# A change to a kernel

A Trainium2 kernel in raw Bass for eight cores. Each change is traced through the code before it is run; then its result is given, and at the end why.

## The inputs

From the reference program:

~~~python
kernel_name = 'mk_adj_preln_d4_adj_r2_3b94be'
~~~

The reference program's inputs, by name, type and shape, before any split over the cores:

~~~text
x: float32 [8, 1024, 128]
adj: int32 [1024, 1024]
L0_gnn_Ws: float32 [128, 64]
L0_gnn_Wt: float32 [128, 64]
L0_gnn_Wc: float32 [128, 128]
L1_gnn_Wq: float32 [128, 128]
L1_gnn_Wk: float32 [128, 128]
L1_gnn_Wv: float32 [128, 128]
L1_gnn_Wo: float32 [128, 128]
L1_gnn_bo: float32 [128]
L2_gnn_W: float32 [128, 128]
L2_gnn_a: float32 [256, 1]
L2_gnn_node_weights: float32 [1024]
L2_gnn_node_bias: float32 [1024]
L2_gnn_ln_gamma: float32 [128]
L2_gnn_ln_beta: float32 [128]
L3_gnn_W: float32 [128, 128]
L3_gnn_a: float32 [256, 1]
~~~

## The kernel

This version passes the check below. Parts that the changes do not touch are left out, as marked.

~~~python
from contextlib import ExitStack
import numpy as np
import concourse.bass as bass
from concourse import mybir
from concourse.alu_op_type import AluOpType as ALU
ACT = mybir.ActivationFunctionType
F32, F16, BF16, I32 = mybir.dt.float32, mybir.dt.float16, mybir.dt.bfloat16, mybir.dt.int32
CORES = 8
P = 128
N = 1024
D = 128
T = N // P
HT = T // 2
HALF = N // 2
HEADS = 4
DH = D // HEADS
# ... lines 17 to 19 left out
ALPHA = 0.2
SPLIT = 64.0
VSCALE = 256.0
SHIFT = 1024.0
PBIAS = float(8 * np.log(2.0))
WK = 3
S2_BANK = 3
ACC_BANK = 5
ACC1_BANK = 7
SPARE_BANK = 5
# ... lines 30 to 47 stand in the diff
        sched.extend(items)
    def s1(layer, u, t, *key_halves):
        return [("S1", layer, u, t, kh) for kh in key_halves]
    put(("LN", 0, 0), ("LN", 0, 1), ("NR", 0, 0), ("T", 0, 0), ("QK", 0, 0, 0), ("QK", 0, 1, 0))
    put(("NR", 0, 1), ("MASK", 0), ("SET1",), ("QL", 0, 0, 0), ("T", 0, 1), ("TURN", 0), ("QK", 0, 1, 1), ("MASK", 1))
    put(*s1(0, 0, 0, 0), ("MASK", 2), *s1(0, 0, 1, 0), ("TURN", 1), *s1(0, 0, 2, 0), ("TURN", 2), ("MASK", 3))
    put(*s1(0, 0, 3, 0), ("TURN", 3), *s1(0, 0, 0, 1), *s1(0, 0, 1, 1), *s1(0, 0, 2, 1), ("V", 0, 0), *s1(0, 0, 3, 1))
    put(("QK", 0, 0, 1), ("QL", 0, 1, 0), ("WARM", 2, 7), ("M", 0, 0), ("QL", 0, 1, 1), ("VL", 0, 0), ("WARM", 4, 7))
# ... lines 56 to 58 left out
    beside = {s: [] for s in range(steps + LAG)}
# ... lines 60 to 69 left out
    for s in range(steps + LAG):
        if s < steps:
            put(("S2", 0, s), ("EXP", 0, s))
        put(*beside[s])
        if 1 <= s <= steps:
            put(("LO", 0, s - 1))
        if s >= LAG:
            put(("AV", 0, s - LAG))
        if s - LAG in (T - 1, 2 * T - 1):
# ... lines 79 to 90 stand in the diff
    waiting += [("M", 1, 2 * HEADS - 1)]
    steps = HT * 2 * HEADS
    half = steps // 2
# ... lines 94 to 100 stand in the diff
            put(("S2", 1, s), ("EXP", 1, s))
        owed += S1_RATE
        rows = []
# ... lines 104 to 110 stand in the diff
        if 1 <= s <= steps:
            put(("LO", 1, s - 1))
        if s >= LAG:
            put(("AV", 1, s - LAG))
        put(*rows)
        if s >= LAG and (s - LAG) % HT == HT - 1:
            put(("OUT", 1, (s - LAG) // HT))
        put(*beside[s])
    put(("WARM", 6), ("G", 2, 0, 0, 0), ("G", 2, 0, 1, 0), ("OT", 1), ("WARM", 3))
    put(("G", 2, 0, 2, 0), ("G", 2, 0, 3, 0), ("WO", 1), ("N2", 0))
    for layer in (2, 3):
        g = [[[("G", layer, hf, t, kh) for t in range(HT)] for kh in range(2)] for hf in range(2)]
# ... lines 123 to 136 stand in the diff
        beside[HT + 2] += [("CB", layer, 1)]
        if layer == 2:
            beside[T + 4] += [("ELU", 0)]
            beside[T + 5] += [("LN", 3, 0)]
            beside[T + 6] += [("NR", 3, 0)]
# ... lines 142 to 148 stand in the diff
                put(("OUT", layer, (s - LAG) // T))
# ... lines 150 to 161 stand in the diff
    return WORK.index(item)
# ... lines 163 to 169 stand in the diff
MASKED = [item for item in SCHEDULE if item[0] == "ZM"]
def nth_masked(layer, s):
    same = [x for x in MASKED if (x[1:] in DVE_MASK) == ((layer, s) in DVE_MASK)]
    return same.index(("ZM", layer, s)) + 1
def acc_place(hf, n):
    if n < 3:
        return (ACC_BANK if hf == 0 else ACC_BANK + 2), n * VW
    return ACC_BANK + 1, hf * VW
def tiles_of(hf):
    return slice(hf * HT, (hf + 1) * HT)
def cols_of(hf):
    return slice(hf * HALF, (hf + 1) * HALF)
def tile_cols(t):
    return slice(t * P, (t + 1) * P)
def build(nc, x, adj, w, out):
    with ExitStack() as ctx:
        def sb(name, shape, dt=F32):
            return ctx.enter_context(nc.sbuf_tensor(name, shape, dt))
        def sem(name):
            return ctx.enter_context(nc.semaphore(name))
        x_sb = sb("x_sb", [P, T, D])
        adj_sb = sb("adj_sb", [P, T, N], I32)
        mask_a = sb("mask_a", [P, T, N], BF16)
        mask_t = sb("mask_t", [P, T, N], BF16)
        ident_f = sb("ident_f", [P, P])
        ident_b = sb("ident_b", [P, P], BF16)
        ident_h = sb("ident_h", [P, P], F16)
# ... lines 197 to 225 left out
        junk_g = sb("junk_g", [P, 2, HALF], BF16)
# ... lines 227 to 230 left out
        p_lo = sb("p_lo", [P, PLACES, 2 * HALF], F16)
        rec = sb("rec", [P, HT])
        raw = hn
        scaled = sb("scaled", [P, HT, D])
        offset = sb("offset", [P, 2, HT])
        v2 = sb("v2", [P, T, VW])
        v3 = sb("v3", [P, T, VW])
        ident_s1 = sb("ident_s1", [P, P])
# ... lines 239 to 246 stand in the diff
        z, zm, p_gat = later(0, 2), later(2, 2), later(4, 2)
        d_all = later(6)
        hp, neg = (later(7)[:, i].rearrange("p (t d) -> p t d", d=D) for i in range(2))
        bank = ctx.enter_context(nc.psum_tensor("bank", [P, 8, HALF], F32))
        x_in = [sem(f"x_in{hf}") for hf in range(2)]
        w_in = [sem(f"w_in{layer}") for layer in range(4)]
        w0_in = {name: sem(f"w0_in_{name}") for name in ("q0", "k0", "v0")}
        adj_in = [sem(f"adj_in{k}") for k in range(T)]
        out_done = sem("out_done")
        idents, blank, rows_set = sem("idents"), sem("blank"), sem("rows_set")
        consts = sem("consts")
        folded, shift_ready = sem("folded"), sem("shift_ready")
        stat_s, var_ready, eps_s, rstd_ready, ln_ready = (
            sem("stat_s"), sem("var_ready"), sem("eps_s"), sem("rstd_ready"), sem("ln_ready"))
        stat2_s, var2_ready, eps2_s, rstd2_ready, offset_ready, n2_ready, scaled_s, v2_ready = (
            sem("stat2_s"), sem("var2_ready"), sem("eps2_s"), sem("rstd2_ready"), sem("offset_ready"), sem("n2_ready"),
            sem("scaled_s"), sem("v2_ready"))
        wk_full = sem("wk_full")
        h_ready = sem("h_ready")
        hi_ready, qk_ready, v_hi, v_lo = sem("hi_ready"), sem("qk_ready"), sem("v_hi"), sem("v_lo")
        raw_ready, v3_ready = sem("raw_ready"), sem("v3_ready")
        st_in = [[[sem(f"st_{name}{h}_{hf}") for hf in range(2)] for h in range(HEADS)] for name in "qk"]
        masked, turned_out = sem("masked"), sem("turned_out")
        s1_done, m_row = sem("s1_done"), sem("m_row")
        s2_full, exp_done = sem("s2_full"), sem("exp_done")
        lo_dve, lo_pool, av_done = sem("lo_dve"), sem("lo_pool"), sem("av_done")
        rec_s, x_out = sem("rec_s"), sem("x_out")
        rec1_s, o_ready, ot_ready, bias_in, wo_out = (
            sem("rec1_s"), sem("o_ready"), sem("ot_ready"), sem("bias_in"), sem("wo_out"))
        gate_s = sem("gate_s")
# ... lines 277 to 283 stand in the diff
                eng.wait_ge(x_in[hf], 16)
            elif layer == 2:
                eng.wait_ge(wo_out, nth("WO", hf))
            else:
                eng.wait_ge(x_out, {1: 0, 3: 2}[layer] + hf + 1)
        def wait_released(eng, kind, *at):
            if kind == "T":
                eng.wait_ge(h_ready, nth(kind, *at))
            elif kind == "QK":
                eng.wait_ge(qk_ready, nth("QL", *at))
            elif kind == "V" and at[0] < 2:
                eng.wait_ge(v_lo, nth("VL", *at))
            elif kind == "V" and at[0] == 2:
                eng.wait_ge(raw_ready, at[1] + 1)
            elif kind == "V":
                eng.wait_ge(v3_ready, at[1] + 1)
            elif kind == "TURN":
                eng.wait_ge(turned_out, nth(kind, *at))
            elif kind == "S1":
                eng.wait_ge(s1_done, nth(kind, *at))
            elif kind == "M":
                eng.wait_ge(m_row, nth(kind, *at))
            elif kind == "OT":
                eng.wait_ge(ot_ready, nth(kind, *at))
            elif kind == "WO":
                eng.wait_ge(wo_out, nth(kind, *at))
            elif kind == "SA":
# ... lines 311 to 316 stand in the diff
                eng.wait_ge(folded, 2)
        def work_bank(*item):
            return bank[:, HELD_BANK[item] if item in HELD_BANK else ROTATED.index(item) % WK]
        def wait_low(eng, layer, s):
            if low_cols(layer, s, True):
                eng.wait_ge(lo_dve, nth_low(layer, s, True))
# ... lines 323 to 329 stand in the diff
            return steps[n][1:] if n >= 0 else None
        def place(layer, s, places):
            return ((2 * T if layer % 2 else 0) + s) % places
        def s2_bank(layer, s):
            return bank[:, S2_BANK + s % 2] if layer == 0 else \
                bank[:, S2_BANK + s % 2 * 2:S2_BANK + s % 2 * 2 + 2]
        block = ctx.enter_context(nc.Block())
        @block.sync
        def _(sp):
# ... lines 339 to 349 left out
            def stack(i, hf, h):
                sp.wait_ge(qk_ready, nth("QL", 1, i, hf))
                high, low, dst = high1[i], low1[i], (st_q, st_k)[i]
                rows = slice(h * DH, (h + 1) * DH)
# ... lines 354 to 375 left out
        def _(pe):
            def take(*item):
                if item not in HELD_BANK:
                    n = ROTATED.index(item)
                    if n >= WK:
                        wait_released(pe, *ROTATED[n - WK])
                return work_bank(*item)
            def transpose_rows(layer, hf):
                bk = take("T", layer, hf)
                for n in range(HT):
                    pe.wait_ge(ln_ready, HT * (nth("NR", layer, hf) - 1) + n + 1)
                    last = pe.transpose(bk[:, tile_cols(n)], hn[:, hf * HT + n], ident_f[:])
                last.then_inc(wk_full, 1)
            def project_qk(layer, i, hf):
# ... lines 390 to 396 left out
                pe.matmul(bk, weight[:], h_t[:, cols_of(hf)], start=True, stop=True).then_inc(wk_full, 1)
            def project_v(layer, hf):
# ... lines 399 to 408 left out
                last.then_inc(wk_full, 1)
            def turn_mask(k):
# ... lines 411 to 414 left out
                last.then_inc(wk_full, 1)
            def query_scores(layer, u, t, kh):
                bk = take("S1", layer, u, t, kh)
                if layer == 0:
                    pe.wait_ge(qk_ready, nth("QL", 0, 0, u))
                    pe.wait_ge(hi_ready, nth("QK", 0, 1, kh))
                    pe.matmul(bk, q_a[:, tile_cols(u * HT + t)], k_a[:, cols_of(kh)], start=True, stop=True)\
                        .then_inc(wk_full, 1)
                else:
                    hf, h = divmod(u, HEADS)
                    if u < 3:
                        pe.wait_ge(hi_ready, max(nth("QK", 1, 0, hf), nth("QK", 1, 1, kh)))
                        rows = slice(h * DH, (h + 1) * DH)
                        q, k = high1[0][rows], high1[1][rows]
                    else:
                        pe.wait_ge(st_in[0][h][hf], 3 * 16)
                        pe.wait_ge(st_in[1][h][kh], 3 * 16)
                        q, k = st_q[h][0:S1_ROW1], st_k[h][0:S1_ROW1]
                    pe.matmul(bk, q[:, tile_cols(hf * HT + t)], k[:, cols_of(kh)], start=True, stop=True)\
                        .then_inc(wk_full, 1)
            def maxima_row(layer, u):
                bk = take("M", layer, u)
                row = S1_ROW0 if layer == 0 else S1_ROW1
                pe.wait_ge(s1_done, max(nth("S1", layer, u, t, 1) for t in range(HT)))
# ... lines 439 to 441 left out
                last.then_inc(wk_full, 1)
            def key_scores(layer, s):
                dst = s2_bank(layer, s)
                if s >= 2:
                    pe.wait_ge(exp_done, nth("EXP", layer, s - 2))
                pe.wait_ge(rows_set, layer + 1)
                if layer == 0:
                    hf, kt = divmod(s, T)
                    pe.wait_ge(qk_ready, max(nth("QL", 0, 1, kh) for kh in range(2)))
                    pe.wait_ge(qk_ready, nth("QL", 0, 0, hf))
                    pe.wait_ge(m_row, nth("M", 0, hf))
# ... lines 453 to 457 left out
                else:
                    u, j = divmod(s, HT)
                    hf, h = divmod(u, HEADS)
                    pe.wait_ge(m_row, nth("M", 1, u))
                    if s == 0:
                        pe.wait_ge(qk_ready, nth("QL", 1, 1, 1))
                    if s == 1:
                        pe.wait_ge(v_lo, nth("VL", 1, 1))
# ... lines 466 to 473 left out
            def weigh_values0(s):
                hf, kt = divmod(s, T)
                pe.wait_ge(v_lo, nth("VL", 0, kt // HT))
                pe.wait_ge(exp_done, nth("EXP", 0, s))
                wait_low(pe, 0, s)
                at = place(0, s, PLACES)
                if s == 0:
                    pe.wait_ge(qk_ready, nth("QL", 0, 0, 1))
                for n in range(HT):
# ... lines 483 to 487 left out
                    pe.matmul(bank[:, bk, col:col + VW], hi, v0[:, kt, 0:VW], start=first, stop=False,
                              skip_group_check=True)
                    pe.matmul(bank[:, bk, col:col + D], hi, v0[:, kt, VW:], start=False, stop=False,
                              skip_group_check=True)
                    last = pe.matmul(bank[:, bk, col:col + VW], lo, v0[:, kt, 0:VW], start=False, stop=(kt == T - 1),
                                     skip_group_check=True)
                last.then_inc(av_done, 1)
            def weigh_values1(s):
                u, j = divmod(s, HT)
                h = u % HEADS
                pe.wait_ge(v_lo, nth("VL", 1, j // 2))
                pe.wait_ge(exp_done, nth("EXP", 1, s))
# ... lines 500 to 507 stand in the diff
                    for n in range(HT):
                        cols = slice(i * HALF + n * P, i * HALF + (n + 1) * P)
                        pe.matmul(bank[:, ACC1_BANK, n * width:(n + 1) * width], p_hi[:, at, cols], v1[:, h, kt],
                                  start=(kt == 0 and n == 0), stop=False, skip_group_check=True)
                        last = pe.matmul(bank[:, ACC1_BANK, n * width:n * width + DH + 1], p_lo[:, at, cols],
                                         v1[:, h, kt, 0:DH + 1], start=False, stop=(kt == T - 1),
                                         skip_group_check=True)
                last.then_inc(av_done, 1)
            def turn_heads(hf):
# ... lines 517 to 520 left out
                last.then_inc(wk_full, 1)
            def project_heads(hf):
                bk = take("WO", hf)
                pe.wait_ge(ot_ready, nth("OT", hf))
# ... lines 525 to 527 left out
                last.then_inc(wk_full, 1)
            def fold_weights():
# ... lines 530 to 536 left out
                pe.matmul(bk[:, D + 2:D + 4], w_sb["vt2"][:], w_s2[:, 0:2], start=False, stop=True,
                          skip_group_check=True).then_inc(wk_full, 1)
            def sum_vectors():
                bk = take("FOLD2")
                pe.wait_ge(folded, 1)
                pe.matmul(bk[:, 0:6], ones_f[:], w_s2[:], start=True, stop=True).then_inc(wk_full, 1)
            def score_columns(layer, hf):
                bk = take("SC", layer, hf)
                pe.wait_ge(folded, 1)
                pe.wait_ge(h_ready, nth("T", layer, hf))
                pair = w_s2[:, 4:6] if layer == 2 else w_s3[:]
                for n in range(HT):
                    last = pe.matmul(bk[:, 2 * n:2 * n + 2], h_t[:, tile_cols(hf * HT + n)], pair, start=(n == 0),
                                     stop=(n == HT - 1), skip_group_check=True)
                last.then_inc(wk_full, 1)
            def spread_s2(layer, hf):
                bk = take("SB", layer, hf)
# ... lines 554 to 560 stand in the diff
                    last = pe.matmul(bk[:, tile_cols(n)], s2_h[:, t:t + 1].to_broadcast([P, P]), ident_h[:],
                                     start=(n == 0), stop=(n == HT - 1), skip_group_check=True)
                last.then_inc(wk_full, 1)
            def spread_s1(layer, hf):
                bk = take("SA", layer, hf)
                pe.wait_ge(sv_ready, nth("SV", layer, hf))
                for n in range(HT):
# ... lines 568 to 573 stand in the diff
                if hf == 1:
                    pe.wait_ge(g_done, nth("G", layer, 1, HT - 1, 0))
                for n in range(HT):
                    last = pe.matmul(bank[:, S2_BANK + hf, tile_cols(n)], c_col[:, hf, n:n + 1].to_broadcast([P, P]),
                                     ident_h[:], start=(n == 0), stop=(n == HT - 1), skip_group_check=True)
                last.then_inc(cb_full, 1)
            def weigh_values(layer, s):
                hf, kt = divmod(s, T)
                if hf == 0:
                    pe.wait_ge(v2_ready if layer == 2 else v3_ready, kt // HT + 1)
                if s == T:
                    pe.wait_ge(g_done, nth("G", layer, 1, HT - 1, 1))
                pe.wait_ge(p_done, nth("EXP", layer, s) - nth("EXP", 2, 0) + 1)
                values = v2 if layer == 2 else v3
                for n in range(HT):
# ... lines 589 to 593 left out
                    bk, col = acc_place(hf, n)
                    first = kt == 0 and n in (0, 3) and not (hf == 1 and n == 3)
                    last = pe.matmul(bank[:, bk, col:col + VW], p_gat[:, s % 4, tile_cols(n)], values[:, kt],
                                     start=first, stop=(kt == T - 1), skip_group_check=True)
                last.then_inc(av_done, 1)
            pe.wait_ge(idents, 1)
            for _ in range(WARM_UP):
                pe.matmul(bank[:, ACC1_BANK, 0:P], ident_b[:], ident_b[:], start=True, stop=True)
# ... lines 602 to 607 stand in the diff
                elif kind == "QK":
                    project_qk(*at)
                elif kind == "V":
                    project_v(*at)
                elif kind == "TURN":
                    turn_mask(*at)
                elif kind == "S1":
                    query_scores(*at)
# ... lines 616 to 631 left out
                    fold_weights()
                elif kind == "FOLD2":
                    sum_vectors()
                elif kind == "SB":
                    spread_s2(*at)
                elif kind == "SA":
                    spread_s1(*at)
                elif kind == "SC":
# ... lines 640 to 647 stand in the diff
                act.wait_ge(wk_full, use_no(*item) + 1)
                return work_bank(*item)
            def negative_rows(layer, hf):
                act.wait_ge(var_ready, nth("LN", layer, hf))
                for n in range(HT):
                    t = hf * HT + n
                    act.activation(hn[:, t], x_sb[:, t], ACT.Identity, bias=mean_var[:, hf, n, 0:1], scale=-1.0)\
                        .then_inc(ln_ready, 1)
            def rectify(layer, hf):
                bk = full("T", layer, hf)
                sign = -1.0 if (layer, hf) in ACT_ROWS else 1.0
                act.activation(h_t[:, cols_of(hf)], bk, ACT.Relu, scale=sign).then_inc(h_ready, 1)
            def high_qk(layer, i, hf):
                bk = full("QK", layer, i, hf)
                dst = (q_a, k_a)[i] if layer == 0 else high1[i]
                act.activation(dst[:, cols_of(hf)], bk, ACT.Copy, scale=SPLIT).then_inc(hi_ready, 1)
            def high_v(layer, hf):
# ... lines 665 to 671 left out
                elif layer == 3:
                    act.wait_ge(rstd_ready, nth("LN", 3, hf))
# ... lines 674 to 681 left out
            def probabilities(layer, s):
# ... lines 683 to 686 left out
                before = previous("EXP", layer, s, PLACES)
                if before is not None:
                    act.wait_ge(av_done, nth("AV", *before))
                flat = src if layer == 0 else src.rearrange("p a b -> p (a b)")
                act.activation(p32[:, at, 0:width], flat, ACT.Exp, scale=scale).then_inc(exp_done, 1)
            def place_maxima(layer, u):
                bk = full("M", layer, u)
                if layer == 0:
                    dst, row = q_b, slice(S1_ROW0, S1_ROW0 + 1)
                    cols = cols_of(u)
                else:
                    dst, row = st_q[u % HEADS], slice(S1_ROW1, S1_ROW1 + 1)
                    cols = cols_of(u // HEADS)
                unit = SPLIT ** 2 * (1.0 if layer == 0 else float(np.sqrt(DH)))
                act.activation(dst[row, cols], bk[row], ACT.Copy, scale=-1.0, bias=PBIAS * unit / SHIFT).then_inc(m_row, 1)
            def gat_probabilities(layer, s):
                hf, kt = divmod(s, T)
                wait_masked(act, layer, s)
                if layer == 3 or s >= 4:
                    act.wait_ge(av_done, nth("AV", *previous("AV", layer, s, 4)))
                act.activation(p_gat[:, s % 4], zm[:, s % 4], ACT.Exp, bias=s_col[:, kt, 1:2]).then_inc(p_done, 1)
# ... lines 708 to 717 left out
            def row_scores(layer, hf):
                bk = full("SA", layer, hf)
                if layer == 3:
                    act.wait_ge(z_done, nth("Z", 2, hf * T + T - 1))
                act.activation(d_all[:, hf], bk, ACT.Copy).then_inc(d_ready, 1)
            def columns(layer, hf):
                act.wait_ge(sv_ready, nth("SV", layer, hf))
                tiles = tiles_of(hf)
                s2 = s_col[:, tiles, 1:2]
                act.activation(s2_fall[:, tiles].unsqueeze(2), s2, ACT.Copy, scale=ALPHA - 1.0).then_inc(sc_ready, 1)
# ... lines 728 to 761 left out
        def _(dve):
            def full(*item):
                dve.wait_ge(wk_full, use_no(*item) + 1)
                return work_bank(*item)
            def norm_stats(layer, hf):
# ... lines 767 to 770 left out
                dve.wait_ge(stat_s, nth("LN", layer, hf))
# ... lines 772 to 774 left out
            def norm_rows(layer, hf):
                if (layer, hf) in ACT_ROWS:
                    return
                if layer < 2:
                    dve.wait_ge(rstd_ready, nth("LN", layer, hf))
                else:
                    dve.wait_ge(var_ready, nth("LN", layer, hf))
                for n in range(HT):
# ... lines 783 to 786 left out
                    else:
                        dve.tensor_scalar(hn[:, t], x_sb[:, t], mean, None, ALU.subtract).then_inc(ln_ready, 1)
# ... lines 789 to 797 left out
            def fold_inputs():
# ... lines 799 to 802 left out
                dve.tensor_scalar(w_sb["v1"][:], w_sb["v1"][:], VSCALE, None, ALU.mult).then_inc(consts, 1)
# ... lines 804 to 809 left out
            def vector_sums():
                dve.tensor_copy(w_s2_sums[:], full("FOLD2")[:, 0:6]).then_inc(folded, 1)
                dve.wait_ge(folded, 2)
                dve.tensor_tensor(s_shift[:], w_sb["shift2"][:].unsqueeze(2).to_broadcast([P, T, 2]),
                                  w_s2_sums[:, 4:6].unsqueeze(1).to_broadcast([P, T, 2]), ALU.mult).then_inc(folded, 1)
            def read_columns(layer, hf):
                cols = full("SC", layer, hf)[:, 0:2 * HT].rearrange("p (t s) -> p t s", s=2)
                tiles = tiles_of(hf)
                if layer == 3:
                    dve.wait_ge(rstd_ready, nth("LN", 3, hf))
# ... lines 820 to 827 left out
                dve.tensor_tensor(s_col[:, tiles], s_part[:], s_shift[:, tiles], ALU.add).then_inc(sc_read, 1)
            def score_values(layer, hf):
# ... lines 830 to 834 left out
                if layer == 2:
                    dve.wait_ge(sc_read, nth("SC", layer, hf))
# ... lines 837 to 840 left out
                    dve.tensor_tensor(s, s, s_part[:], ALU.subtract).then_inc(sv_s, 1)
                    dve.wait_ge(sv_s, 5 * hf + 3)
                    dve.wait_ge(rstd2_ready, hf + 1)
                    dve.tensor_tensor(s, s, each_token(rstd[:, hf]), ALU.mult).then_inc(sv_s, 1)
                    dve.wait_ge(sv_s, 5 * hf + 4)
                    dve.tensor_tensor(s, s, each_score(w_s2_sums[:, 2:4]), ALU.add).then_inc(sv_s, 1)
                    dve.wait_ge(sv_s, 5 * hf + 5)
                else:
                    dve.wait_ge(sc_read, nth("SC", layer, hf))
                dve.tensor_copy(s2_h[:, tiles_of(hf)].unsqueeze(2), s[:, :, 1:2]).then_inc(sv_ready, 1)
# ... lines 851 to 853 left out
            def low_qk(layer, i, hf):
                bk = full("QK", layer, i, hf)
                cols = cols_of(hf)
                dve.wait_ge(hi_ready, nth("QK", layer, i, hf))
                if layer == 1:
                    rest(low1[i][:, cols], bk, SPLIT, high1[i][:, cols]).then_inc(qk_ready, 1)
                elif i == 0:
                    dve.tensor_copy(q_b[0:DK, cols], q_a[0:DK, cols])
                    rest(q_a[DK:P, cols], bk[DK:P], SPLIT, q_a[DK:P, cols]).then_inc(qk_ready, 1)
                else:
                    rest(k_b[0:DK, cols], bk[0:DK], SPLIT, k_a[0:DK, cols]).then_inc(qk_ready, 1)
            def low_v(layer, hf):
                bk = full("V", layer, hf)
                tiles = tiles_of(hf)
                dve.wait_ge(v_hi, nth("V", layer, hf))
# ... lines 869 to 871 left out
                else:
                    dve.tensor_tensor(v1[:, :, tiles, DH + 1:AW - 1].rearrange("p h t d -> p t h d"),
                                      bk.rearrange("p (t h d) -> p t h d", t=HT, h=HEADS),
                                      v1[:, :, tiles, 0:DH].rearrange("p h t d -> p t h d"),
                                      ALU.subtract).then_inc(v_lo, 1)
# ... lines 877 to 886 left out
            def make_mask(k):
                dve.wait_ge(adj_in[k], 16)
                dve.tensor_scalar(mask_a[:, k], adj_sb[:, k], 0.0, -BIG, ALU.is_le, ALU.mult).then_inc(masked, 1)
            def row_maxima(layer, u, t, kh):
# ... lines 891 to 894 left out
                if kh == 0:
                    least, dst = -3.0e38, mx_half[:, layer, u, t:t + 1]
                else:
                    dve.wait_ge(s1_done, nth("S1", layer, u, t, 0))
                    least, dst = mx_half[:, layer, u, t:t + 1], mx[:, layer, u, t:t + 1]
                dve.tensor_tensor_reduce(junk[:, nth("S1", layer, u, t, kh) % WK], bk, mask_a[:, hf * HT + t, cols_of(kh)],
                                         1.0 / SHIFT, least, ALU.add, ALU.max, dst).then_inc(s1_done, 1)
            def low_parts(layer, s):
                dve.wait_ge(exp_done, nth("EXP", layer, s))
# ... lines 904 to 906 left out
            def divide_rows(layer, hf, dst, add):
# ... lines 908 to 910 left out
                bk, _ = acc_place(hf, 0)
                dens = bank[:, bk, 0:3 * VW].rearrange("p (t c) -> p t c", t=3)[:, :, D:VW]
                dve.reciprocal(rec[:, 0:3].unsqueeze(2), dens).then_inc(rec_s, 1)
# ... lines 914 to 919 left out
            def add_rows(layer, hf):
                rows = lambda n: x_sb[:, hf * HT + n]
                divide_rows(layer, hf, rows, rows).then_inc(x_out, 1)
            def head_rows(u):
# ... lines 924 to 930 left out
                dve.tensor_tensor(o_sum[:], sums[:, :, 0, 0:DH], o_sum[:], ALU.add).then_inc(rec1_s, 1)
                if h == 0 and hf == 1:
                    dve.wait_ge(ot_ready, nth("OT", 0))
# ... lines 934 to 936 left out
            def add_heads(hf):
# ... lines 938 to 940 left out
                dve.tensor_tensor(xs, xs, bk.rearrange("p (t d) -> p t d", t=HT), ALU.add).then_inc(wo_out, 1)
            def gat_out(hf):
                divide_rows(2, hf, lambda n: hp[:, n], lambda n: v2[:, hf * HT + n, 0:D]).then_inc(hp_s, 1)
                dve.wait_ge(hp_s, hf + 1)
                xs = x_sb[:, tiles_of(hf)]
                dve.scalar_tensor_tensor(out=xs, in0=hp[:], scalar=0.0, in1=xs, op0=ALU.max, op1=ALU.add)\
                    .then_inc(pos_s, 1)
            def elu(hf):
                xs = x_sb[:, tiles_of(hf)]
                dve.wait_ge(elu_ready, hf + 1)
# ... lines 951 to 976 stand in the diff
                dve.wait_ge(d_ready, nth("SA", layer, hf))
# ... lines 978 to 991 stand in the diff
                if kind == "LN":
                    norm_stats(*at)
                elif kind == "CONST1":
                    fold_inputs()
                elif kind == "FOLD":
                    fold_weights()
                elif kind == "FOLD2":
# ... lines 999 to 1023 left out
                        gat_out(at[1])
                elif kind == "ELU":
                    elu(*at)
                elif kind == "WO":
                    add_heads(*at)
                elif kind == "LN2":
                    value_stats(*at)
                elif kind == "G":
# ... lines 1032 to 1037 stand in the diff
                    masked_exponents(*at)
        @block.gpsimd
        def _(pool):
            def constants():
                for ident in (ident_f, ident_b, ident_h):
                    pool.memset(ident[:], 0.0).then_inc(blank, 1)
                pool.memset(minus_half[:], -0.5).then_inc(blank, 1)
                for k, ident in enumerate((ident_f, ident_b, ident_h)):
# ... lines 1046 to 1053 left out
                pool.memset(v0[:, :, D:VW], VSCALE).then_inc(rows_set, 1)
            def constants1():
                pool.wait_ge(rows_set, 1)
                pool.wait_ge(ln_ready, HT * nth("NR", 0, 1))
# ... lines 1058 to 1069 left out
                pool.memset(v3[:, :, D:VW], 1.0).then_inc(rows_set, 1)
            def inverse_root(layer, hf):
                pool.wait_ge(var_ready, nth("LN", layer, hf))
                pool.tensor_scalar(var_eps[:, hf], mean_var[:, hf, :, 1], EPS, None, ALU.add).then_inc(eps_s, 1)
                pool.wait_ge(eps_s, nth("LN", layer, hf))
                pool.tensor_tensor(rstd[:, hf], var_eps[:, hf], minus_half[:], ALU.pow).then_inc(rstd_ready, 1)
                if layer == 2:
                    pool.wait_ge(folded, 1)
                    pool.wait_ge(rstd_ready, nth("LN", 2, hf))
                    pool.tensor_tensor(gate[:, tiles_of(hf)], gate1[:, tiles_of(hf)], rstd[:, hf], ALU.mult).then_inc(gate_s, 1)
            def value_root(hf):
                pool.wait_ge(var2_ready, hf + 1)
                pool.tensor_scalar(var_eps[:, hf], mean_var[:, hf, :, 1], EPS, None, ALU.add).then_inc(eps2_s, 1)
                pool.wait_ge(eps2_s, 2 * hf + 1)
                pool.tensor_tensor(rstd[:, hf], var_eps[:, hf], minus_half[:], ALU.pow).then_inc(rstd2_ready, 1)
                pool.tensor_scalar(offset[:, hf], mean_var[:, hf, :, 0], -1.0, None, ALU.mult).then_inc(eps2_s, 1)
                pool.wait_ge(eps2_s, 2 * hf + 2)
                pool.wait_ge(rstd2_ready, hf + 1)
                pool.tensor_tensor(offset[:, hf], offset[:, hf], rstd[:, hf], ALU.mult).then_inc(offset_ready, 1)
            def low_parts(layer, s):
                pool.wait_ge(exp_done, nth("EXP", layer, s))
# ... lines 1091 to 1093 left out
            def node_shifts():
                pool.wait_ge(folded, 1)
                pool.wait_ge(ln_ready, HT * nth("NR", 1, 1))
# ... lines 1097 to 1100 left out
            def add_bias(hf):
                pool.wait_ge(w_in[1], 16 * 5)
                pool.wait_ge(ln_ready, HT * nth("NR", 1, 1))
# ... lines 1104 to 1106 left out
            def scale_values(hf):
# ... lines 1108 to 1110 left out
                    pool.wait_ge(v2_ready, 1)
                pool.tensor_tensor(scaled[:], raw[:, tiles_of(hf)], w_sb["gamma2"][:].unsqueeze(1).to_broadcast([P, HT, D]),
                                   ALU.mult).then_inc(scaled_s, 1)
                pool.wait_ge(scaled_s, hf + 1)
                pool.tensor_tensor(v2[:, tiles_of(hf), 0:D], scaled[:],
                                   w_sb["beta2"][:].unsqueeze(1).to_broadcast([P, HT, D]), ALU.add).then_inc(v2_ready, 1)
            def masked_exponents(layer, s):
# ... lines 1118 to 1129 stand in the diff
                elif kind == "LO" and low_cols(*at, False):
                    low_parts(*at)
                elif kind == "BIAS":
# ... lines 1133 to 1139 stand in the diff
                elif kind == "ZM" and tuple(at) not in DVE_MASK:
                    masked_exponents(*at)
def kernel(x, adj, L0_gnn_Ws, L0_gnn_Wt, L0_gnn_Wc, L1_gnn_Wq, L1_gnn_Wk, L1_gnn_Wv, L1_gnn_Wo, L1_gnn_bo, L2_gnn_W,
           L2_gnn_a, L2_gnn_node_weights, L2_gnn_node_bias, L2_gnn_ln_gamma, L2_gnn_ln_beta, L3_gnn_W, L3_gnn_a):
    import concourse.bacc as bacc
    from concourse.bass_utils import run_bass_kernel_spmd
    def rows(v):
        return np.broadcast_to(np.asarray(v)[None, :], (P, len(v)))
# ... lines 1148 to 1172 left out
~~~

## The check

Each version is built for the chip and then run in the instruction-level simulator with its race detector on. The run must end, and the outputs must be finite and agree with the reference within bounds. A version can fail by a data race, a semaphore race, a deadlock, NaN or inf, wrong values, a read of memory that it has not written, or a refusal by the build. The simulator fills memory that was never written with NaN and refuses most reads of bytes that still belong to an earlier tile. The race detector takes semaphore waits and drains, with what follows from them, as order. Queue order serves between TensorE's matmuls and transposes, except in the row-tile case below; on another engine it does not order a compute instruction's write after an earlier compute instruction's read, whatever the distance. It also counts as data races, when nothing orders them, two engines on one PSUM bank and 32-partition quadrant, reads included; two matmuls from different row tiles of one tiling mode into one bank and quadrant; and two Pool instructions in which different Q7 cores both read or both write the same 16 partitions, the cores being counted from each operand's start partition. A wait on an engine's compute instruction covers its earlier compute instructions. Most reads of SBUF or PSUM bytes last written under another tensor's name are refused, padding included.

## Change 1, to the kernel above

~~~diff
--- before.py
+++ after.py
@@ -30,18 +30,19 @@
 VW = D + 1
 LAG = 3
 S1_RATE = 2.5
-S1_LEAD = 2.0
+S1_LEAD = -2.5
 WARM_UP = 56
 PLACES = 6
 DVE_LOW0 = (0, 2, 3, 5, 6)
-ALL_DVE1 = 24
+DVE_LOW1 = (21, 22, 24, 25, 26, 28, 29, 30, 31)
 AW = 2 * (DH + 1)
 ACT_ROWS = ((2, 0),)
-DVE_MASK = ((2, 7), (3, 7), (3, 10), (3, 13), (3, 15))
+DVE_MASK = ((3, 10), (3, 13), (3, 15))
 S1_ROW0, S1_ROW1 = DK, 3 * DH
 L1_BEFORE = ((3, ("LN", 1, 0)), (6, ("NR", 1, 0)))
-L2_BEFORE = ((4, ("OT", 0)), (5, ("WO", 0)), (6, ("LN", 2, 0)), (8, ("NR", 2, 0)), (9, ("T", 2, 0)),
-             (10, ("V", 2, 0), ("SC", 2, 0)), (11, ("LN2", 0)), (15, ("SV", 2, 0)), (16, ("SB", 2, 0)))
+L2_BEFORE = ((4, ("OT", 0)), (5, ("WO", 0)), (6, ("LN", 2, 0)), (8, ("ROOT", 2, 0), ("NR", 2, 0)),
+             (9, ("T", 2, 0)), (10, ("V", 2, 0), ("SC", 2, 0)), (11, ("LN2", 0)), (12, ("ROOT2", 0)),
+             (16, ("SV", 2, 0)), (17, ("SB", 2, 0)))
 def make_schedule():
     sched = []
     def put(*items):
@@ -79,12 +80,13 @@
             put(("OUT", 0, (s - LAG) // T))
         if s == steps - 1:
             put(("T", 1, 0))
-    put(("QK", 1, 1, 0), ("QK", 1, 0, 0), ("LN", 1, 1), ("QL", 1, 1, 0), ("QL", 1, 0, 0), ("V", 1, 0), ("WARM", 6, 4))
-    put(("NR", 1, 1), ("T", 1, 1), ("BIAS", 0), *s1(1, 0, 0, 0), ("QK", 1, 1, 1), *s1(1, 0, 1, 0), *s1(1, 0, 2, 0))
-    put(*s1(1, 0, 3, 0), ("V", 1, 1), *s1(1, 0, 0, 1), *s1(1, 0, 1, 1), ("QK", 1, 0, 1), *s1(1, 0, 2, 1), *s1(1, 0, 3, 1))
-    put(("WARM", 5, 3), ("M", 1, 0), ("WARM", 3, 3), ("QL", 1, 1, 1), ("VL", 1, 0), ("VL", 1, 1))
+    put(("QK", 1, 1, 0), ("QK", 1, 0, 0), ("LN", 1, 1), ("QL", 1, 1, 0), ("QL", 1, 0, 0), ("V", 1, 0), ("WARM", 9, 4))
+    put(("NR", 1, 1), ("T", 1, 1), ("BIAS", 0), *s1(1, 0, 0, 0), ("WARM", 2, 4), ("QK", 1, 1, 1), *s1(1, 0, 1, 0))
+    put(*s1(1, 0, 2, 0), *s1(1, 0, 3, 0), ("V", 1, 1), *s1(1, 0, 0, 1), *s1(1, 0, 1, 1), ("WARM", 3, 3), *s1(1, 0, 2, 1))
+    put(*s1(1, 0, 3, 1), ("WARM", 5, 3), ("M", 1, 0), ("QL", 1, 1, 1), ("VL", 1, 0), ("VL", 1, 1))
+    put(*s1(1, 1, 0, 0), *s1(1, 1, 1, 0), *s1(1, 1, 2, 0))
     put(("SHIFT",), ("BIAS", 1))
-    waiting = [x for kh in range(2) for t in range(HT) for x in s1(1, 1, t, kh)]
+    waiting = [x for kh in range(2) for t in range(HT) for x in s1(1, 1, t, kh)][3:]
     for u in range(2, 2 * HEADS):
         scores = [x for kh in range(2) for t in range(HT) for x in s1(1, u, t, kh)]
         waiting += scores[0:1] + [("M", 1, u - 1)] + scores[1:]
@@ -94,7 +96,7 @@
     beside = {s: [] for s in range(steps + LAG)}
     for later, *items in L2_BEFORE:
         beside[half + later] += items
-    beside[0] += [("QL", 1, 0, 1)]
+    beside[5] += [("QK", 1, 0, 1), ("QL", 1, 0, 1)]
     owed = S1_LEAD
     for s in range(steps + LAG):
         if s < steps:
@@ -104,7 +106,7 @@
         while waiting and (owed >= 1 or waiting[0][0] == "M"):
             item = waiting.pop(0)
             if item[0] == "M":
-                rows.append(item)
+                rows += [("FILL", 16), item] if item == ("M", 1, 1) else [item]
             else:
                 put(item)
             owed -= 1 if item[0] == "S1" else 0
@@ -123,14 +125,14 @@
         if layer == 2:
             put(("LN", 2, 1), ("WARM", 12), ("NR", 2, 1), ("T", 2, 1), ("WARM", 3), *g[1][0][0:2], ("V", 2, 1))
             put(("SC", 2, 1), ("SA", 2, 0), ("V2", 0), ("LN2", 1), *g[1][0][2:], ("WARM", 12), ("SV", 2, 1), ("SB", 2, 1))
-            put(("WARM", 8), ("N2", 1), *g[0][1], ("V2", 1), ("C", 2, 0), ("CB", 2, 0))
+            put(("WARM", 13), ("N2", 1), *g[0][1], ("V2", 1), ("C", 2, 0), ("CM", 2, 0), ("CB", 2, 0))
         else:
-            put(("SC", 3, 0), ("SV", 3, 0), ("SB", 3, 0), ("ELU", 1), ("LN", 3, 1), ("V", 3, 0), ("WARM", 8))
+            put(("SC", 3, 0), ("WARM", 6), ("SV", 3, 0), ("SB", 3, 0), ("ELU", 1), ("LN", 3, 1), ("V", 3, 0), ("WARM", 5))
             put(("NR", 3, 1), ("T", 3, 1), ("WARM", 2), *g[0][0], ("SC", 3, 1), ("SV", 3, 1), g[1][0][0])
-            put(("SB", 3, 1), *g[0][1], ("V", 3, 1), ("SA", 3, 0), ("C", 3, 0), ("CB", 3, 0), *g[1][0][1:3])
+            put(("SB", 3, 1), *g[0][1], ("V", 3, 1), ("SA", 3, 0), ("WARM", 5), ("C", 3, 0), ("CM", 3, 0), ("CB", 3, 0))
         steps = 2 * T
         beside = {s: [] for s in range(steps + LAG)}
-        beside[0] += [("SA", layer, 1)] + ([("G", 3, 1, 3, 0)] if layer == 3 else [])
+        beside[0] += [("CM", layer, 1), ("SA", layer, 1)] + (g[1][0][1:] if layer == 3 else [])
         for t in range(HT):
             beside[1 + t] += [("G", layer, 1, t, 1)]
         beside[HT + 1] += [("C", layer, 1)]
@@ -142,7 +144,7 @@
             beside[T + 7] += [("T", 3, 0)]
         for s in range(steps + LAG):
             if s < steps:
-                put(("Z", layer, s), ("ZM", layer, s), ("EXP", layer, s))
+                put(*([("ZF", layer, s)] if s < 2 else [("Z", layer, s), ("ZM", layer, s)]), ("EXP", layer, s))
             if s >= LAG:
                 put(("AV", layer, s - LAG))
             if s - LAG in (T - 1, 2 * T - 1):
@@ -150,12 +152,12 @@
             put(*beside[s])
     return sched
 SCHEDULE = make_schedule()
-ON_WORK_BANKS = ("FOLD", "T", "QK", "V", "TURN", "S1", "M", "OT", "WO", "SB", "SA", "SC", "FOLD2")
+ON_WORK_BANKS = ("FOLD", "T", "QK", "V", "TURN", "S1", "M", "OT", "WO", "SB", "SA", "SC", "FOLD2", "CM")
 WORK = [item for item in SCHEDULE if item[0] in ON_WORK_BANKS]
 def nth(*item):
     return [x for x in SCHEDULE if x[0] == item[0]].index(item) + 1
 HELD_BANK = {("QK", 0, 1, 0): 3, ("QK", 0, 1, 1): 4, ("T", 1, 0): 5, ("T", 1, 1): 3, ("QK", 1, 1, 1): 4, ("V", 1, 0): 6,
-             ("V", 1, 1): 5, ("QK", 1, 0, 1): 7, ("V", 0, 0): 5, ("QK", 0, 0, 1): 6,
+             ("V", 1, 1): 5, ("V", 0, 0): 5, ("QK", 0, 0, 1): 6,
              ("SB", 2, 0): 4, ("SB", 2, 1): 7, ("SB", 3, 0): 4, ("SB", 3, 1): 7}
 ROTATED = [item for item in WORK if item not in HELD_BANK]
 def use_no(*item):
@@ -163,7 +165,7 @@
 def low_cols(layer, s, vector):
     if layer == 0:
         return slice(0, HALF) if (s % 8 in DVE_LOW0 or s == 2 * T - 1) == vector else None
-    return slice(0, 2 * HALF) if (s >= ALL_DVE1) == vector else None
+    return slice(0, 2 * HALF) if (s in DVE_LOW1) == vector else None
 LOWS = [item for item in SCHEDULE if item[0] == "LO"]
 def nth_low(layer, s, vector):
     return sum(low_cols(*x[1:], vector) is not None for x in LOWS[:LOWS.index(("LO", layer, s)) + 1])
@@ -239,8 +241,7 @@
         s2_h = sb("s2_h", [P, T], F16)
         s_col, s_part = sb("s_col", [P, T, 2]), sb("s_part", [P, HT, 2])
         s2_fall = sb("s2_fall", [P, T])
-        g_max = sb("g_max", [P, T, 2])
-        g_both, fall = sb("g_both", [P, 2, HT]), sb("fall", [P, 2, HT])
+        g_half, fall = sb("g_half", [P, T]), sb("fall", [P, 2, HT])
         c_col = sb("c_col", [P, 2, HT], F16)
         def later(k, blocks=1):
             return adj_sb[:, k:k + blocks].bitcast(F32).rearrange("p a (b c) -> p (a b) c", c=HALF)
@@ -277,7 +278,7 @@
         sc_read, sv_s, sv_ready = sem("sc_read"), sem("sv_s"), sem("sv_ready")
         sc_ready = sem("sc_ready")
         g_done, c_s, c_ready, cb_full, d_ready = sem("g_done"), sem("c_s"), sem("c_ready"), sem("cb_full"), sem("d_ready")
-        z_done, zm_dve, zm_pool, p_done = sem("z_done"), sem("zm_dve"), sem("zm_pool"), sem("p_done")
+        z_done, zf_done, zm_dve, zm_pool, p_done = sem("z_done"), sem("zf_done"), sem("zm_dve"), sem("zm_pool"), sem("p_done")
         hp_s, pos_s, neg_s, elu_ready = sem("hp_s"), sem("pos_s"), sem("neg_s"), sem("elu_ready")
         def wait_rows(eng, layer, hf):
             if layer == 0:
@@ -311,6 +312,8 @@
                 eng.wait_ge(d_ready, nth("SA", *at))
             elif kind == "SC":
                 eng.wait_ge(sc_read, nth(kind, *at))
+            elif kind == "CM":
+                eng.wait_ge(zf_done, nth("ZF", *at))
             elif kind == "FOLD":
                 eng.wait_ge(folded, 1)
             elif kind == "FOLD2":
@@ -323,7 +326,10 @@
             if low_cols(layer, s, False):
                 eng.wait_ge(lo_pool, nth_low(layer, s, False))
         def wait_masked(eng, layer, s):
-            eng.wait_ge(zm_dve if (layer, s) in DVE_MASK else zm_pool, nth_masked(layer, s))
+            if s < 2:
+                eng.wait_ge(zf_done, nth("ZF", layer, s))
+            else:
+                eng.wait_ge(zm_dve if (layer, s) in DVE_MASK else zm_pool, nth_masked(layer, s))
         def previous(kind, layer, s, places):
             steps = [item for item in SCHEDULE if item[0] == kind and (item[1] < 2) == (layer < 2)]
             n = steps.index((kind, layer, s)) - places
@@ -500,8 +506,6 @@
                 wait_low(pe, 1, s)
                 if j == 0 and u > 0:
                     pe.wait_ge(o_ready, u)
-                if s == 0:
-                    pe.wait_ge(qk_ready, nth("QL", 1, 0, 1))
                 at, width = place(1, s, PLACES), AW
                 for i in range(2):
                     kt = 2 * j + i
@@ -554,7 +558,7 @@
                 if hf == 0 and layer == 2:
                     pe.wait_ge(exp_done, nth("EXP", 1, HT * 2 * HEADS - 2))
                 if hf == 0 and layer == 3:
-                    pe.wait_ge(z_done, 2 * T)
+                    pe.wait_ge(z_done, nth("Z", 2, 2 * T - 1))
                 pe.wait_ge(sv_ready, nth("SV", layer, hf))
                 for n in range(HT):
                     t = hf * HT + n
@@ -568,6 +572,14 @@
                     t = hf * HT + n
                     last = pe.matmul(bk[:, tile_cols(n)], s_col[:, t, 0:1].to_broadcast([P, P]), ident_s1[:],
                                      start=(n == 0), stop=(n == HT - 1), skip_group_check=True)
+                last.then_inc(wk_full, 1)
+            def masked_shifts(layer, s):
+                bk = take("CM", layer, s)
+                pe.matmul(bk, ident_b[:], mask_t[:, s, cols_of(0)], start=True, stop=False, skip_group_check=True)
+                pe.wait_ge(c_ready, nth("C", layer, 0))
+                for n in range(HT):
+                    last = pe.matmul(bk[:, tile_cols(n)], c_col[:, 0, n:n + 1].to_broadcast([P, P]), ident_h[:],
+                                     start=False, stop=(n == HT - 1), skip_group_check=True)
                 last.then_inc(wk_full, 1)
             def spread_c(layer, hf):
                 pe.wait_ge(c_ready, nth("C", layer, hf))
@@ -602,6 +614,10 @@
             def keep_warm(products, at=SPARE_BANK):
                 for _ in range(products):
                     pe.matmul(bank[:, at], ident_b[:], mask_a[:, 0, 0:HALF], start=True, stop=True)
+            def keep_busy(products):
+                for _ in range(products):
+                    pe.matmul(bank[:, ACC1_BANK, HALF - P:], ident_b[:], mask_a[:, 0, 0:P], start=False, stop=False,
+                              skip_group_check=True)
             for kind, *at in SCHEDULE:
                 if kind == "T":
                     transpose_rows(*at)
@@ -640,8 +656,12 @@
                     score_columns(*at)
                 elif kind == "CB":
                     spread_c(*at)
+                elif kind == "CM":
+                    masked_shifts(*at)
                 elif kind == "WARM":
                     keep_warm(*at)
+                elif kind == "FILL":
+                    keep_busy(*at)
         @block.scalar
         def _(act):
             def full(*item):
@@ -951,26 +971,29 @@
                 dve.wait_ge(pos_s, hf + 1)
                 dve.scalar_tensor_tensor(out=xs, in0=neg[:], scalar=-1.0, in1=xs, op0=ALU.add, op1=ALU.add)\
                     .then_inc(x_out, 1)
+            def g_max(hf):
+                return bank[:, ACC_BANK + 1, 2 * VW + hf * HT:2 * VW + (hf + 1) * HT]
             def neighbour_maxima(layer, hf, t, kh):
                 n = nth("G", layer, hf, t, kh)
                 bk = full("SB", layer, kh)
                 if n > 2:
                     dve.wait_ge(g_done, n - 2)
-                dve.tensor_tensor_reduce(junk_g[:, n % 2], bk, mask_a[:, hf * HT + t, cols_of(kh)],
-                                         1.0, -3.0e38, ALU.add, ALU.max, g_max[:, hf * HT + t, kh:kh + 1])\
-                    .then_inc(g_done, 1)
+                half = g_half[:, hf * HT + t:hf * HT + t + 1]
+                if kh == 0:
+                    least, dst = -3.0e38, half
+                else:
+                    dve.wait_ge(g_done, nth("G", layer, hf, t, 0))
+                    least, dst = half, g_max(hf)[:, t:t + 1]
+                dve.tensor_tensor_reduce(junk_g[:, n % 2], bk, mask_a[:, hf * HT + t, cols_of(kh)], 1.0, least,
+                                         ALU.add, ALU.max, dst).then_inc(g_done, 1)
             def shifts(layer, hf):
                 last_g = nth("G", layer, hf, HT - 1, 1)
-                done = 2 * (nth("C", layer, hf) - 1)
                 dve.wait_ge(g_done, last_g)
-                s1 = s_col[:, tiles_of(hf), 0:1]
-                both = g_max[:, tiles_of(hf)]
-                dve.tensor_tensor(g_both[:, hf].unsqueeze(2), both[:, :, 0:1], both[:, :, 1:2], ALU.max).then_inc(c_s, 1)
-                dve.wait_ge(c_s, done + 1)
-                dve.scalar_tensor_tensor(out=fall[:, hf].unsqueeze(2), in0=s1, scalar=ALPHA - 1.0,
-                                         in1=g_both[:, hf].unsqueeze(2), op0=ALU.mult, op1=ALU.subtract).then_inc(c_s, 1)
-                dve.wait_ge(c_s, done + 2)
-                dve.scalar_tensor_tensor(out=c_col[:, hf], in0=g_both[:, hf], scalar=-ALPHA, in1=fall[:, hf], op0=ALU.mult,
+                s1, most = s_col[:, tiles_of(hf), 0:1], g_max(hf)
+                dve.scalar_tensor_tensor(out=fall[:, hf].unsqueeze(2), in0=s1, scalar=ALPHA - 1.0, in1=most.unsqueeze(2),
+                                         op0=ALU.mult, op1=ALU.subtract).then_inc(c_s, 1)
+                dve.wait_ge(c_s, nth("C", layer, hf))
+                dve.scalar_tensor_tensor(out=c_col[:, hf], in0=most, scalar=-ALPHA, in1=fall[:, hf], op0=ALU.mult,
                                          op1=ALU.min).then_inc(c_ready, 1)
             def exponents(layer, s):
                 hf, kt = divmod(s, T)
@@ -978,14 +1001,22 @@
                 dve.wait_ge(cb_full, nth("CB", layer, hf))
                 dve.wait_ge(sc_ready, nth("SV", layer, 1))
                 if layer == 3 or s >= 4:
-                    wait_masked(dve, *previous("ZM", layer, s, 4))
+                    wait_masked(dve, *previous("EXP", layer, s, 4))
                 dve.scalar_tensor_tensor(out=z[:, s % 4], in0=d_all[:, hf], scalar=s2_fall[:, kt:kt + 1],
                                          in1=bank[:, S2_BANK + hf], op0=ALU.max, op1=ALU.add).then_inc(z_done, 1)
+            def first_exponents(layer, s):
+                dve.wait_ge(d_ready, nth("SA", layer, 0))
+                dve.wait_ge(sc_ready, nth("SV", layer, 0))
+                if layer == 3:
+                    before = previous("EXP", layer, s, 4)
+                    dve.wait_ge(p_done, nth("EXP", *before) - nth("EXP", 2, 0) + 1)
+                dve.scalar_tensor_tensor(out=zm[:, s % 4], in0=d_all[:, 0], scalar=s2_fall[:, s:s + 1],
+                                         in1=full("CM", layer, s), op0=ALU.max, op1=ALU.add).then_inc(zf_done, 1)
             def masked_exponents(layer, s):
                 hf, kt = divmod(s, T)
                 dve.wait_ge(z_done, nth("Z", layer, s))
                 if layer == 3 or s >= 4:
-                    before = previous("ZM", layer, s, 4)
+                    before = previous("EXP", layer, s, 4)
                     dve.wait_ge(p_done, nth("EXP", *before) - nth("EXP", 2, 0) + 1)
                 dve.tensor_tensor(zm[:, s % 4], z[:, s % 4], mask_t[:, kt, cols_of(hf)], ALU.add).then_inc(zm_dve, 1)
             for kind, *at in SCHEDULE:
@@ -1032,6 +1063,8 @@
                     neighbour_maxima(*at)
                 elif kind == "C":
                     shifts(*at)
+                elif kind == "ZF":
+                    first_exponents(*at)
                 elif kind == "Z":
                     exponents(*at)
                 elif kind == "ZM" and tuple(at) in DVE_MASK:
@@ -1118,12 +1151,12 @@
                 hf, kt = divmod(s, T)
                 pool.wait_ge(z_done, nth("Z", layer, s))
                 if layer == 3 or s >= 4:
-                    before = previous("ZM", layer, s, 4)
+                    before = previous("EXP", layer, s, 4)
                     pool.wait_ge(p_done, nth("EXP", *before) - nth("EXP", 2, 0) + 1)
                 pool.tensor_tensor(zm[:, s % 4], z[:, s % 4], mask_t[:, kt, cols_of(hf)], ALU.add).then_inc(zm_pool, 1)
             constants()
             for kind, *at in SCHEDULE:
-                if kind == "LN":
+                if kind == "ROOT" or kind == "LN" and ("ROOT", *at) not in SCHEDULE:
                     inverse_root(*at)
                 elif kind == "SET1":
                     constants1()
@@ -1133,7 +1166,7 @@
                     add_bias(*at)
                 elif kind == "SHIFT":
                     node_shifts()
-                elif kind == "LN2":
+                elif kind == "ROOT2" or kind == "LN2" and ("ROOT2", *at) not in SCHEDULE:
                     value_root(*at)
                 elif kind == "V2":
                     scale_values(*at)
~~~

### Trace

1. The diff, in order.
- Constants: `S1_LEAD` -2.5, `DVE_LOW1` replaces `ALL_DVE1`, smaller `DVE_MASK`, `ROOT`/`ROOT2` in `L2_BEFORE`.
- Schedule, layer 1: more `WARM`, three early `S1(1,1)`, `QK(1,0,1)` moved to step 5, `FILL` before `M(1,1)`.
- Schedule, layers 2 and 3: `CM` items; `ZF` replaces `Z`/`ZM` for s < 2.
- `ON_WORK_BANKS` gains `CM`; `HELD_BANK` loses `("QK",1,0,1)`; `low_cols` changes.
- `g_max` and `g_both` leave SBUF; `g_half` [P, T] arrives; semaphore `zf_done` is new.
- `wait_released`, `wait_masked`: new cases. `weigh_values1` loses the QL wait.
- PE: `masked_shifts`, `keep_busy`.
- DVE: `g_max(hf)` in PSUM bank 6, `neighbour_maxima`, `shifts`, `first_exponents`.
- Pool: dispatch of `ROOT`/`ROOT2`, and `previous("EXP")` in the masked exponents.

2. S1 pacing. `owed` starts at -2.5: s=0 gives 0; s=1 gives 2.5, so two S1; s=2 gives 3.0, so three. That spends the five `S1(1,1)` left by `[3:]`. At s=3, 2.5 emits the first S1 of unit 2, then `M(1,1)` with `FILL` goes into `rows`, after `AV(1,0)`. `S2(1,4)` needs `m_row` of M(1,1) and is issued at s=4. The order holds.

3. `FILL` writes `bank[:, ACC1_BANK, HALF - P:]`, columns 384..511 of bank 7. The accumulators take 4·66 = 264 columns, so they are disjoint. `start=False` leaves their bits alone. Could DVE be reading bank 7 then? Unit 0's `OUT` comes at s=6, after `AV(1,3)`, which follows the FILL on PE. Both are PE writes before that reader; nothing collides.

4. The removed wait `if s == 0: pe.wait_ge(qk_ready, nth("QL", 1, 0, 1))` guarded bank 7 while QK(1,0,1) was held there. It now rotates over banks 0..2, with `take` waiting on the item three earlier. Who needs its data? S1 units 4 and up, through `st_in`. Unit 4's S1 follow 5 + 16 others, well past step 5. That closes.

5. `CM` counts. `masked_shifts` increments `wk_full` once, PE issues WORK in schedule order, and `full("CM", …)` waits for `use_no + 1`. Rotated order in layer 2 is V(2,1), SC(2,1), SA(2,0), CM(2,0), CM(2,1), SA(2,1). CM(2,0) waits on V(2,1), CM(2,1) on SC(2,1), SA(2,1) on SA(2,0). None depends on a later ZF. T(3,0), three after CM(2,0), waits `zf_done` of ZF(2,0), issued long before. No cycle shows here.

6. `CM` values. The first matmul starts the whole bank with `mask_t[:, s, cols_of(0)]`; four more add the c columns. DVE forms max(d, s2_fall[s]) plus that sum, which is the old Z plus ZM for hf=0, kt=s. One PSUM tensor input is used, as the PSUM page of the Trainium skill requires.

7. `zm` and `z` slots. ZF(3,0) writes slot 0 and waits `p_done` for EXP(2,12), the last reader. Z(2,4) writes z slot 0 after `wait_masked` on EXP(2,0), which picks `zf_done`. Z(3,2) waits on EXP(2,14), slot 2, through the masked semaphore. `MASKED` now counts only s ≥ 2, and no s < 2 is passed to `nth_masked`. These counts agree.

8. `low_cols` still splits each LO between exactly one of DVE and Pool; `wait_low` uses the same predicate. Pool `ROOT(2,0)` is the only LN root moved, and it precedes LN(2,1) in the schedule, so `rstd_ready` keeps its numbering. The waits in `value_stats` are left out, so its order against the later ROOT cannot be read from printed lines.

9. `g_max(hf)` returns `bank[:, ACC_BANK + 1, 2 * VW + hf * HT:…]`: bank 6, columns 258..265 on all partitions. `neighbour_maxima` with kh=1 writes its result there; `shifts` reads it. Who else uses bank 6? `acc_place(hf, 3)` returns `ACC_BANK + 1, hf * VW`: bank 6, columns 0..128 or 129..257. Addresses are disjoint, but the check counts two engines on one bank and quadrant.

10. Are they separated in time for hf=0? G(2,0,t,1) and C(2,0) precede `CM(2,0)`, which waits `c_ready`, and AV comes later on PE. The hf=0 maxima close against AV.

11. And for hf=1? `beside[1 + t] += [("G", layer, 1, t, 1)]` puts these at steps 1..4 and C(layer,1) at step 5. AV(layer,0) is put at step 3. In layer 2, DVE runs ZF0, ZF1, G(1,0,1), Z2, G(1,1,1), Z3, G(1,2,1), Z4, G(1,3,1), Z5, C(2,1). PE runs CM(2,1), SA(2,1), AV(2,0), AV(2,1), and only later CB(2,1).

12. What does AV(2,0) wait for? `v2_ready` ≥ 1 and `p_done` ≥ 1, that is EXP(2,0), which needs only ZF(2,0). The wait `if s == T: pe.wait_ge(g_done, nth("G", layer, 1, HT - 1, 1))` applies at s=8, not at s=0. `spread_c` for hf=1 waits `c_ready`, but it sits at step 6, behind AV(2,0) on PE. CM(2,1) waits C(2,0) only. So AV(2,0), n=3, writes bank 6 with no printed order against DVE's G(2,1,2,1) and G(2,1,3,1). AV(2,0), AV(2,1) and AV(2,2) also precede CB, with no printed order against the bank 6 reads in C(2,1).

13. Could the omitted lines in the loop of `weigh_values` close it? They are left out and unchanged; before the change the maxima were in SBUF and needed no such wait. The printed lines give no order. The skill's PSUM page states that a different address in the same bank and quadrant still collides. Layer 3 has the same pattern.

14. Weighing: slots, counts, values and pacing close. The shared bank 6 does not: PE accumulates there for hf=0 while DVE writes and reads the hf=1 maxima, and the lack of order does not depend on timing. The forecast is a data race through a PSUM bank conflict, first met near AV(2,0). The remaining doubt is the omitted lines of that loop.

Verdict before the run: it fails with a data race (chance of passing: 22 in 100).

### Result

The version failed with a data race.

~~~text
PsumBankConflict: PSUM bank conflict (core 0): PE WRITE(bank) and the earlier DVE WRITE(bank) both use PSUM bank 6, partitions 0-31, and nothing orders them: the earlier instruction is DVE instruction #395 and engine PE is only synchronized with DVE instructions through #390.
Prior Instruction I-3514 : DVE TENSOR_TENSOR_REDUCE_ADD_MAX wait:S[g_done]>=6 out=[dt.bfloat16@junk_g_set:[[1024, 128], [1, 512]], dt.float32@bank_set+3335:[[4096, 128], [1, 1]]] in=[dt.float32@bank_set+3584:[[4096, 128], [1, 512]], dt.bfloat16@mask_a_set+5632:[[8192, 128], [1, 512]], dt.float32@g_half_set+5:[[8, 128], [1, 1]], 1] isa_opcode=174 verify=True op_name=TENSOR_TENSOR_REDUCE_ADD_MAX rd1_en=True subdim=0 shape=CustomDveShape.TTSS imm2=0.0 row=1 perf_max=0 stateful=False 
Current Instruction I-2235 :  PE Matmult out=[dt.float32@bank_set+3072:[[4096, 128], [1, 129]]] in=[dt.float32@v2_set:[[1032, 128], [1, 129]], dt.float32@adj_sb_set+4480:[[8192, 128], [1, 128]]] start_tensor_calc=True stop_tensor_calc=False tile_size=(128, 128) tile_position=(0, 0)  update:S[av_done]++1
~~~

## Trying a fix

Steps 9 to 12 hold. The earlier DVE write at `bank_set+3335` is bank 6, column 263, from G(2,1,1,1). The PE write at `bank_set+3072` is AV(2,0), n=3. PE is synchronized only through DVE #390, not #395. The repair moves the hf=1 maxima to a bank that PE leaves alone until C(layer,1).

~~~diff
--- before.py
+++ after.py
@@ -973,5 +973,6 @@
                     .then_inc(x_out, 1)
             def g_max(hf):
-                return bank[:, ACC_BANK + 1, 2 * VW + hf * HT:2 * VW + (hf + 1) * HT]
+                bk, col = (ACC_BANK + 1, 2 * VW) if hf == 0 else (S2_BANK + 1, 0)
+                return bank[:, bk, col:col + HT]
             def neighbour_maxima(layer, hf, t, kh):
                 n = nth("G", layer, hf, t, kh)
@@ -983,5 +984,5 @@
                     least, dst = -3.0e38, half
                 else:
-                    dve.wait_ge(g_done, nth("G", layer, hf, t, 0))
+                    dve.wait_ge(g_done, nth("G", layer, hf, HT - 1, 0))
                     least, dst = half, g_max(hf)[:, t:t + 1]
                 dve.tensor_tensor_reduce(junk_g[:, n % 2], bk, mask_a[:, hf * HT + t, cols_of(kh)], 1.0, least,
~~~

Bank 4 holds SB(layer,0), whose last reader is G(layer,1,3,0); the widened `g_done` wait puts the hf=1 writes after all four such reads. PE next writes bank 4 in CB(layer,1), which waits for `c_ready` of C(layer,1), in both layers. The hf=0 maxima stay in bank 6, closed by CM's wait. Every widened wait names an earlier G, so no cycle arises. The main risk is a second fault in ZF or CM that the first one hid. Chance of passing: 84 in 100.

The patched version passed the check.

In the run the check finds no conflict over the hf = 1 maxima in bank 4; the patched version was not run on a chip. The patch cures the fault and keeps both maxima in PSUM. It adds a wait of G(3,1,0,1) on G(3,1,3,0); elsewhere the `n - 2` wait already gives the widened order. "all four such reads" undercounts: the wait covers eight. No run tested the widened wait alone.

## Why change 1 failed

The deciding rule, from the check and the Trainium skill's PSUM page, is bank and quadrant, so disjoint columns do not help. That page measured a TensorE write against a VectorE write as an error, with VectorE writes mostly dropped: a chip would be harmed if the accesses overlap in time (not run). Before the change the maxima stood in SBUF, so AV needed no wait on them.

The trace in hindsight. Steps 9 to 12 decided it; the cause was right.

Step 12 is false in "CM(2,1) waits C(2,0) only": `take` also waits on `sc_read` for SC(2,1), as step 5 said. That wait gives no order against the hf = 1 maxima. The section on the fix, which says that steps 9 to 12 hold, is too broad by that clause.

Step 12's pairs were incomplete: it named G(2,1,2,1) and G(2,1,3,1), whereas the reported write is the earlier G(2,1,1,1). By the printed waits G(2,1,0,1) is open against AV(2,0) too, since DVE issues it after ZF(2,0). It also listed AV(2,0) to AV(2,2) before CB(2,1); AV(2,3) at s = 6 precedes it too.

The result settles step 13's doubt: the omitted loop lines hold no closing wait. Layer 3's same pattern was not run to failure; the repaired `g_max` covers it as well. Step 8 left the order of `value_stats` unread; the patched version passed with it unchanged.

To carry over. When a result moves from SBUF into spare columns of a PSUM bank, check every other engine's use of that bank, for each half separately: a wait that covers hf = 0 may come too late for hf = 1.
